# Moving the weight-sign preparation to the scalar engine and the low-half subtraction of the first nine blocks to the GpSimd engine

A Trainium2 kernel in raw Bass, reviewed for correctness before it was run.

## The reference

~~~python
import numpy as np
import jax
import jax.numpy as jnp
def _softmax(x, axis=-1):
    return jax.nn.softmax(x, axis=axis)
def _gelu(x):
    return jax.nn.gelu(x, approximate=True)
def _silu(x):
    return jax.nn.silu(x)
def _sigmoid(x):
    return jax.nn.sigmoid(x)
def _layernorm(x, axis=-1, eps=1e-5):
    m = jnp.mean(x, axis=axis, keepdims=True)
    v = jnp.var(x, axis=axis, keepdims=True)
    return (x - m) / jnp.sqrt(v + eps)
def _scatter_add(tgt, idx, src, axis=0):
    return tgt.at[idx].add(src)
def _segment_sum(src, seg, n):
    return jax.ops.segment_sum(src, seg, n)
kernel_name = 'mk_conv_preact_d2_conv_nchw256_0a9304'
def setup_inputs(seed: int = 0):
    np.random.seed(seed)
    _w = jnp.asarray
    def _rec_inputs():
        import jax
        import jax.numpy as jnp
        _gk = jax.random.key(seed)
        x = -0.0003957 + 1 * jax.random.normal(jax.random.fold_in(_gk, 1), (16, 256, 56, 56), jnp.float32)
        return x
    x = _rec_inputs()
    def _L0_conv_setup():
        import jax, jax.numpy as jnp
        import numpy as np
        GROUPS = 16
        GROUP_SIZE = 16
        K = 3
        KK = K * K
        BN_EPS = 1e-05
        key = jax.random.key(seed)
        ks = jax.random.split(key, 6)
        B, C, H, W = (16, 256, 56, 56)
        mid = C // 4
        x = jax.random.normal(ks[0], (B, C, H, W), dtype=jnp.float32)
        w1 = jax.random.normal(ks[1], (mid, C), dtype=jnp.float32) * (1.0 / np.sqrt(C))
        bn_gamma = jnp.ones((mid,), dtype=jnp.float32)
        bn_beta = jnp.zeros((mid,), dtype=jnp.float32)
        bn_mean = jax.random.normal(ks[2], (mid,), dtype=jnp.float32) * 0.1
        bn_var = jax.random.uniform(ks[3], (mid,), dtype=jnp.float32, minval=0.5, maxval=1.5)
        w2 = jax.random.normal(ks[4], (KK * GROUPS, mid), dtype=jnp.float32) * (1.0 / np.sqrt(mid))
        b2 = jax.random.normal(ks[5], (KK * GROUPS,), dtype=jnp.float32) * 0.01
        return {'x': x, 'w1': w1, 'bn_gamma': bn_gamma, 'bn_beta': bn_beta, 'bn_mean': bn_mean, 'bn_var': bn_var, 'w2': w2, 'b2': b2}
    _L0_conv_all = _L0_conv_setup()
    _L0_conv_in = {k: v for k, v in _L0_conv_all.items() if k in ('w1', 'bn_gamma', 'bn_beta', 'bn_mean', 'bn_var', 'w2', 'b2', )}
    del _L0_conv_all
    def _L1_conv_setup():
        import jax, jax.numpy as jnp
        import numpy as np
        C_OUT, C_IN, K = (256, 256, 3)
        STRIDE, PAD = (1, 1)
        def _binary_conv(x, weights):
            real_w = weights.reshape(C_OUT, C_IN, K, K)
            scale = jax.lax.stop_gradient(jnp.mean(jnp.abs(real_w), axis=(1, 2, 3), keepdims=True))
            bin_no_grad = scale * jnp.sign(real_w)
            clipped = jnp.clip(real_w, -1.0, 1.0)
            bin_w = jax.lax.stop_gradient(bin_no_grad - clipped) + clipped
            return jax.lax.conv_general_dilated(x, bin_w, window_strides=(STRIDE, STRIDE), padding=[(PAD, PAD), (PAD, PAD)], dimension_numbers=('NCHW', 'OIHW', 'NCHW'))
        key = jax.random.key(seed)
        kx, kw = jax.random.split(key)
        x = jax.random.normal(kx, (32, C_IN, 56, 56), dtype=jnp.float32)
        weights = jax.random.uniform(kw, (C_OUT * C_IN * K * K, 1), dtype=jnp.float32) * 0.001
        return {'x': x, 'weights': weights}
    _L1_conv_all = _L1_conv_setup()
    _L1_conv_in = {k: v for k, v in _L1_conv_all.items() if k in ('weights', )}
    del _L1_conv_all
    return {
        "x": x,
        "L0_conv_w1": _L0_conv_in["w1"],
        "L0_conv_bn_gamma": _L0_conv_in["bn_gamma"],
        "L0_conv_bn_beta": _L0_conv_in["bn_beta"],
        "L0_conv_bn_mean": _L0_conv_in["bn_mean"],
        "L0_conv_bn_var": _L0_conv_in["bn_var"],
        "L0_conv_w2": _L0_conv_in["w2"],
        "L0_conv_b2": _L0_conv_in["b2"],
        "L1_conv_weights": _L1_conv_in["weights"],
    }
def reference(x, L0_conv_w1, L0_conv_bn_gamma, L0_conv_bn_beta, L0_conv_bn_mean, L0_conv_bn_var, L0_conv_w2, L0_conv_b2, L1_conv_weights):
    import jax
    import jax.numpy as jnp
    def _L0_conv_ref(x, w1, bn_gamma, bn_beta, bn_mean, bn_var, w2, b2):
        import jax, jax.numpy as jnp
        import numpy as np
        GROUPS = 16
        GROUP_SIZE = 16
        K = 3
        KK = K * K
        BN_EPS = 1e-05
        B, C, H, W = x.shape
        t = jnp.einsum('bchw,oc->bohw', x, w1)
        scale = bn_gamma / jnp.sqrt(bn_var + BN_EPS)
        t = t * scale[None, :, None, None] + (bn_beta - bn_mean * scale)[None, :, None, None]
        t = jax.nn.relu(t)
        weight = jnp.einsum('bchw,oc->bohw', t, w2) + b2[None, :, None, None]
        weight = weight.reshape(B, GROUPS, 1, KK, H, W)
        xp = jnp.pad(x, ((0, 0), (0, 0), (1, 1), (1, 1)))
        patches = jnp.stack([xp[:, :, i:i + H, j:j + W] for i in range(K) for j in range(K)], axis=2)
        patches = patches.reshape(B, GROUPS, GROUP_SIZE, KK, H, W)
        out = (weight * patches).sum(axis=3).reshape(B, C, H, W)
        return out
    def _L1_conv_ref(x, weights):
        import jax, jax.numpy as jnp
        import numpy as np
        C_OUT, C_IN, K = (256, 256, 3)
        STRIDE, PAD = (1, 1)
        def _binary_conv(x, weights):
            real_w = weights.reshape(C_OUT, C_IN, K, K)
            scale = jax.lax.stop_gradient(jnp.mean(jnp.abs(real_w), axis=(1, 2, 3), keepdims=True))
            bin_no_grad = scale * jnp.sign(real_w)
            clipped = jnp.clip(real_w, -1.0, 1.0)
            bin_w = jax.lax.stop_gradient(bin_no_grad - clipped) + clipped
            return jax.lax.conv_general_dilated(x, bin_w, window_strides=(STRIDE, STRIDE), padding=[(PAD, PAD), (PAD, PAD)], dimension_numbers=('NCHW', 'OIHW', 'NCHW'))
        return _binary_conv(x, weights)
    def _gn(v, G=32, eps=1e-5):
        B_, C_, H_, W_ = v.shape
        g = v.reshape(B_, G, C_ // G, H_, W_)
        m = jnp.mean(g, axis=(2, 3, 4), keepdims=True)
        s = jnp.var(g, axis=(2, 3, 4), keepdims=True)
        return ((g - m) / jnp.sqrt(s + eps)).reshape(v.shape)
    def _ln_c(v, eps=1e-6):
        m = jnp.mean(v, axis=1, keepdims=True)
        s = jnp.var(v, axis=1, keepdims=True)
        return (v - m) / jnp.sqrt(s + eps)
    def _ln_t(v, eps=1e-5):
        m = jnp.mean(v, axis=-1, keepdims=True)
        s = jnp.var(v, axis=-1, keepdims=True)
        return (v - m) / jnp.sqrt(s + eps)
    def _to_tokens(v):
        B_, C_, H_, W_ = v.shape
        return v.reshape(B_, C_, H_ * W_).transpose(0, 2, 1)
    def _from_tokens(t, like):
        B_, C_, H_, W_ = like.shape
        return t.transpose(0, 2, 1).reshape(B_, C_, H_, W_)
    x = x + _L0_conv_ref(_gn(x), L0_conv_w1, L0_conv_bn_gamma, L0_conv_bn_beta, L0_conv_bn_mean, L0_conv_bn_var, L0_conv_w2, L0_conv_b2)
    x = x + _L1_conv_ref(_gn(x), L1_conv_weights)
    return x
_drawn_inputs = setup_inputs
def setup_inputs(seed=0):
    import zlib
    import numpy as np
    out = dict(_drawn_inputs(seed))
    spreads = {'L0_conv_bn_gamma': (1.0, 0.2), 'L0_conv_bn_beta': (0.0, 0.1)}
    factors = {'L0_conv_b2': 4.909, 'L1_conv_weights': 8.0}
    for name, (base, spread) in spreads.items():
        noise = np.random.default_rng([zlib.crc32(name.encode()), seed]).standard_normal(out[name].shape)
        drawn = base * np.exp(spread * noise) if base else spread * noise
        out[name] = jnp.asarray(drawn.astype(out[name].dtype))
    for name, factor in factors.items():
        out[name] = (out[name] * factor).astype(out[name].dtype)
    return out
~~~

## The kernel before

This version passed the check below.

Parts that the change does not touch are left out, as marked.

~~~python
from contextlib import ExitStack
import concourse.bass as bass
from concourse import mybir
F32 = mybir.dt.float32
F16 = mybir.dt.float16
ALU = mybir.AluOpType
ACT = mybir.ActivationFunctionType
P = 128
KT = 2
H = W = 56
ROWS = 8
BLK = ROWS * W
NB = H // ROWS
PIX = H * W
HP = H + 2
TAPS = 9
MID = 64
GROUPS = 16
WROWS = 2 * GROUPS
TPT = 3
WT = TAPS // TPT
GN_EPS = 1e-5
BN_EPS = 1e-5
LOSCALE = 2048.0
WSCALE = 32.0
XSCALE = 256.0
W1SCALE = 64.0
RING = 4
SUMS = TAPS - 1
CONV_LAG = 2
PIECES = 8
STEPS = 12
# ... lines 33 to 38 left out
def program(nc, x, w1t, bn, w2t, b2_rows, conv_w, tap_sel, group_avg, identity, half_scale, low_mask, out):
    B = x.shape[0]
    pairs = (B - 4) // 2
    assert B % 2 == 0 and B >= 4
    def iterations(eng, step):
        def fixed(n):
            step(Image(n, n % 2, n < B, n + 1 < B, 1 <= n <= B, 2 <= n, n + 2 < B))
# ... lines 46 to 55 left out
    with ExitStack() as ctx:
        def sb(name, shape, dt=F32):
            return ctx.enter_context(nc.sbuf_tensor(name, shape, dt))
        def sem(name):
            return ctx.enter_context(nc.semaphore(name))
        X = sb("X", [P, 2, KT, PIX])
        X1 = sb("X1", [P, 2, KT, PIX])
        XN = sb("XN", [P, KT, HP, HP])
        HL = sb("HL", [P, 2, HP, KT, HP], F16)
        PROD = sb("PROD", [P, RING, KT, BLK])
        T = sb("T", [P, 2, BLK], F16)
        WH = sb("WH", [TPT * WROWS, 2, BLK], F16)
        WZ = sb("WZ", [TPT * WROWS, 2, WT, BLK], F16)
        CW = sb("CW", [P, 2, KT, TAPS, KT * P], F16)
        XS = sb("XS", [P, 2, KT, BLK], F16)
# ... lines 71 to 75 left out
        SEL = sb("SEL", [TPT * WROWS, TPT, P], F16)
        GAVG = sb("GAVG", [P, P])
        HSC = sb("HSC", [P, 1])
        MASK = sb("MASK", [TPT * WROWS, 1])
        BN = sb("BN", [P, 4])
        BNF = sb("BNF", [P, 9])
        ONES = sb("ONES", [P, 1])
        CSC = sb("CSC", [P, KT])
        JUNK = [sb("JUNK_X", [P, 2, KT * PIX // PIECES], F16), sb("JUNK_X1", [P, 2, KT * BLK], F16)]
        PART = sb("PART", [P, 2, 2, PIECES])
        TOT = sb("TOT", [P, 2, 2])
        AGG = sb("AGG", [P, 2, 2])
        GRP = sb("GRP", [P, 2, 2])
        MSQ = sb("MSQ", [P, 2])
        DIF = sb("DIF", [P, 2])
        VAR = sb("VAR", [P, 2])
        SD = sb("SD", [P, 2])
        RS0 = sb("RS0", [P, 2])
        TMP = sb("TMP", [P, 2])
        NORM = sb("NORM", [P, 2, 2, 2])
        NORM_UP = sb("NORM_UP", [P, 2, 2, 2])
        BACK = sb("BACK", [P, 2, 2])
        PS = ctx.enter_context(nc.psum_tensor("PS", [P, 8, 512], F32))
        HID, WTILE, BCAST, SCR, CONV = 0, 1, 2, 4, 6
        STAT = slice(BLK, BLK + 2)
# ... lines 101 to 135 left out
        CONSTS = 9
        SETUP = 18
        spare = X1[:, 1, :, :].rearrange("p t s -> p (t s)")
        WRAW = spare[:, 0:KT * TAPS * KT * P]
        IDENT = spare[:, KT * TAPS * KT * P:KT * TAPS * KT * P + P]
        LAST = spare[:, KT * TAPS * KT * P + P:KT * TAPS * KT * P + P + KT * BLK].rearrange("p (t s) -> p t s", t=KT)
        W1F = spare[:, KT * TAPS * KT * P + P + KT * BLK:][:, 0:KT * 2 * MID].rearrange("p (t m) -> p t m", t=KT)
        TENSOR_TAPS = (0, 2, 4, 6)
        POOL_TAPS = (1, 3, 5, 7)
        EARLY = NB + CONV_LAG
        def early(g):
            return isinstance(g, int) and g < EARLY
        def sum_banks(g):
            return PS[:, SCR:SCR + KT, 0:BLK] if g < NB else PS[:, CONV:CONV + KT, 0:BLK]
        def rows_of(j):
            return slice(1 + ROWS * j, 1 + ROWS * (j + 1))
        def cols_of(j):
            return slice(BLK * j, BLK * (j + 1))
        def grid(ap):
            return ap.rearrange("p (r c) -> p r c", c=W)
        def conv_block(im, j):
            if j >= CONV_LAG:
                return (im.n - 1, 1 - im.parity, j - CONV_LAG) if im.before else None
            return (im.n - 2, im.parity, j + NB - CONV_LAG) if im.before2 else None
        def last_conv_block(im, j):
            if j >= 1:
                return conv_block(im, j - 1)
            return (im.n - 2, im.parity, NB - 1 - CONV_LAG) if im.before2 else None
        def next_block(im, j):
            if j + 1 < NB:
                return (im.n, im.parity, j + 1) if im.here else None
            return (im.n + 1, 1 - im.parity, 0) if im.after else None
        def norm_block(im, j):
            if j < NB - 2:
                return (im.n, im.parity, j + 2) if im.here else None
            return (im.n + 1, 1 - im.parity, j - (NB - 2)) if im.after else None
        block = ctx.enter_context(nc.Block())
        @block.sync
        def _(sp):
            def image(dram, n):
                return dram[n] if isinstance(n, int) else dram[bass.ds(n, 1)].rearrange("a p t s -> (a p) t s")
            def load_image(src, parity):
                for t in range(KT):
                    sp.dma_start(X[:, parity, t, :], src[:, t, :]).then_inc(x_loaded[t], 16)
            load_image(x_dram[0], 0)
            for dst, src in ((GAVG[:, :], group_avg), (W1F, w1t), (BN[:, :], bn), (W2F[:, :], w2t),
                             (B2[:, 0, :], b2_rows), (SEL[:, :, :], tap_sel), (HSC[:, :], half_scale), (MASK[:, :], low_mask),
                             (IDENT, identity)):
                sp.dma_start(dst, src).then_inc(consts_loaded, 16)
            sp.dma_start(WRAW, conv_w).then_inc(convw_loaded, 16)
            for t in range(KT):
                sp.wait_ge(x_loaded[t], 16)
            load_image(x_dram[1], 1)
            def step(im):
                for j in range(NB):
# ... lines 191 to 197 left out
                    if j == NB - 2 and im.after2:
                        sp.wait_ge(xh_ready, (im.n + 1) * NB)
                        load_image(image(x_dram, im.n + 2), im.parity)
            iterations(sp, step)
            for b in range(NB):
                sp.wait_ge(stored[b], 16 * B)
        @block.gpsimd
        def _(pool):
            pool.memset(HL[:, :, :, :, :].rearrange("p h r t c -> p (h r t c)").bitcast(F32), 0.0).then_inc(border_ready, 1)
            def sum_block_early(g, acc):
                terms = [PROD[:, k % RING, :, :] for k in POOL_TAPS]
                if g > 0:
                    pool.wait_ge(added, g * SUMS)
                pool.wait_ge(prod_done, g * TAPS + POOL_TAPS[1] + 1)
                pool.tensor_tensor(acc, terms[0], terms[1], ALU.add).then_inc(added, 2)
                for i in range(2, len(terms)):
                    pool.wait_ge(added, g * SUMS + i)
                    pool.wait_ge(prod_done, g * TAPS + POOL_TAPS[i] + 1)
                    pool.tensor_tensor(acc, acc, terms[i], ALU.add).then_inc(added, 1)
                pool.wait_ge(added, g * SUMS + len(terms))
                pool.wait_ge(last_ready, g + 1)
                pool.tensor_tensor(acc, acc, LAST, ALU.add).then_inc(added, SUMS - len(terms))
            def step(im):
                if not im.here:
                    return
                n, parity = im.n, im.parity
                for j in range(NB):
                    g = n * NB + j
                    acc = X1[:, parity, :, cols_of(j)]
                    if isinstance(n, int) and (n, j) == (1, 0):
                        pool.wait_ge(abs_summed, 2)
                    if early(g):
                        sum_block_early(g, acc)
                        continue
                    if later(n - 1):
                        pool.wait_ge(stored[j], (n - 1) * 16)
                    for k in range(1, SUMS):
                        if k > 1:
                            pool.wait_ge(added, g * SUMS + k)
                        if k < SUMS - 1:
                            pool.wait_ge(prod_done, g * TAPS + k + 1)
                        else:
                            pool.wait_ge(last_ready, g + 1)
                        pool.tensor_tensor(acc, PROD[:, 0, :, :] if k == 1 else acc, PROD[:, k % RING, :, :], ALU.add
                                           ).then_inc(added, 2 if k == 1 else 1)
            iterations(pool, step)
        @block.scalar
        def _(act):
            def piece_sums(kind, src, piece, before):
                for h, func in enumerate((ACT.Identity, ACT.Square)):
                    junk = JUNK[kind][:, h, :].rearrange("p (a b) -> p a b", b=src.shape[2])
                    if later(before + h - 1):
# ... lines 250 to 252 left out
            def x_piece(n, parity, piece):
                t, quarter = divmod(piece, PIECES // KT)
                if quarter == 0:
                    act.wait_ge(x_loaded[t], (n + 1) * 16)
# ... lines 257 to 259 left out
            def x_piece_sum(piece):
                t, quarter = divmod(piece, PIECES // KT)
                if quarter == 0:
                    act.wait_ge(x_loaded[t], 16)
                size = KT * PIX // PIECES
                if piece >= 2:
                    act.wait_ge(sums_ready[0], 2 * (piece - 1))
                act.activation(JUNK[0][:, piece % 2, :], X[:, 0, t, quarter * size:(quarter + 1) * size], ACT.Identity,
                               accum_out=PART[:, 0, 0, piece:piece + 1]).then_inc(sums_ready[0], 2)
            def x1_piece(n, parity, b):
# ... lines 270 to 273 left out
            def normalise(n, parity, b):
                if b == 0 or (b == 1 and isinstance(n, int) and n == 0):
                    act.wait_ge(chain[0], (n + 1) * STEPS)
                last_reader = (n - 1) * NB + min(b + 1, NB - 1) + 1
                if later(last_reader):
                    act.wait_ge(prod_done, last_reader * TAPS)
                act.activation(XN[:, :, rows_of(b), 1:1 + W],
                               X[:, parity, :, cols_of(b)].rearrange("p t (r c) -> p t r c", c=W), ACT.Identity,
                               bias=NORM_UP[:, 0, parity, 1:2], scale=NORM_UP[:, 0, parity, 0:1]).then_inc(xn_ready, 1)
            def normalise_high(n, parity, b):
                if later(n * NB + b):
                    act.wait_ge(hidden_done, n * NB + b)
                act.activation(XS[:, 0, :, :], X[:, parity, :, cols_of(b)], ACT.Identity, bias=NORM_UP[:, 0, parity, 1:2],
                               scale=NORM_UP[:, 0, parity, 0:1]).then_inc(xh_ready, 1)
            def hidden(g, buf):
                act.wait_ge(hidden_done, g + 1)
                if later(g - 1):
                    act.wait_ge(tile_done, (g - 1) * WT)
                act.activation(T[:, buf, :], PS[:, HID, 0:BLK], ACT.Relu, bias=BNF[:, 5:6], scale=BNF[:, 8:9]
                               ).then_inc(u_ready, 1)
                low = PS[MID:P, HID, 0:BLK]
                act.wait_ge(u_ready, 2 * g + 1)
                act.activation(low, low, ACT.Relu, bias=BNF[MID:P, 7:8], scale=BNF[MID:P, 6:7]).then_inc(u_ready, 1)
            def high(g, i, buf):
                act.wait_ge(tile_done, g * WT + i + 1)
                if later(g * WT + i - 1):
                    act.wait_ge(z_ready, g * WT + i - 1)
                act.activation(WH[:, buf, :], PS[0:TPT * WROWS, WTILE, 0:BLK], ACT.Identity,
                               bias=B2[:, 2, i:i + 1], scale=MASK[:, :]).then_inc(high_ready, 1)
            def split(n, parity, b, slot):
                if b == 0:
# ... lines 305 to 308 left out
                act.wait_ge(last_ready, slot)
                last_reader = (n - 1) * NB + min(b + 1, NB - 1) + 1
                if later(last_reader):
                    act.wait_ge(conv_done, last_reader * KT)
                src = X1[:, parity, :, cols_of(b)]
                act.activation(PS[:, SCR:SCR + KT, 0:BLK], src, ACT.Identity, bias=NORM_UP[:, 1, parity, 1:2],
                               scale=NORM_UP[:, 1, parity, 0:1])
                act.activation(HL[:, 0, rows_of(b), :, 1:1 + W].rearrange("p r t c -> p t r c"),
                               src.rearrange("p t (r c) -> p t r c", c=W), ACT.Identity,
                               bias=NORM[:, 1, parity, 1:2], scale=NORM[:, 1, parity, 0:1]).then_inc(split_ready, 1)
            def root(kind, n):
                act.wait_ge(chain[kind], n * STEPS + 6)
                act.activation(SD[:, kind:kind + 1], VAR[:, kind:kind + 1], ACT.Sqrt).then_inc(sd_ready[kind], 1)
            act.wait_ge(ones_ready, 1)
            act.activation(SD[:, 1:2], ONES[:, :], ACT.Sqrt)
            for piece in range(PIECES):
                x_piece_sum(piece)
            act.wait_ge(consts_ready, 1)
            act.activation(BNF[:, 1:2], BNF[:, 0:1], ACT.Sqrt).then_inc(bn_sqrt, 1)
            root(0, 0)
# ... lines 329 to 337 left out
            def step(im):
                for j in range(NB):
                    nxt = next_block(im, j)
                    slot = min(im.n * NB + j, B * NB) if isinstance(im.n, int) else im.n * NB + j
                    if nxt:
                        n, parity, b = nxt
# ... lines 344 to 347 left out
                    if im.before and j >= 1:
                        split(im.n - 1, 1 - im.parity, j if j > 1 else 0, slot)
                    if norm_block(im, j):
                        normalise(*norm_block(im, j))
                        normalise_high(*norm_block(im, j))
                    if im.before and j == 1:
                        split(im.n - 1, 1 - im.parity, 1, slot)
# ... lines 355 to 360 left out
                    if 2 * j < PIECES and im.after:
                        for piece in (2 * j, 2 * j + 1):
                            x_piece(im.n + 1, 1 - im.parity, piece)
                    if nxt:
                        high(g, 1, (buf + 1) % 2)
                    if j == 0 and im.before:
                        root(1, im.n - 1)
                    if j == 4 and im.after:
                        root(0, im.n + 1)
                    if j == 4 and isinstance(im.n, int) and im.n == 0:
                        act.wait_ge(signs_ready, 3 * KT * TAPS)
                        act.activation(WRAW, WRAW, ACT.Abs).then_inc(abs_ready, 1)
            iterations(act, step)
        @block.vector
        def _(dve):
            def link(ins, kind, value):
                ins.then_inc(chain[kind], 1)
                dve.wait_ge(chain[kind], value)
            def channel_stats(kind, n):
                pieces = PIECES if kind == 0 else NB
                dve.wait_ge(sums_ready[kind], (n + 1) * pieces * 2)
                link(dve.tensor_reduce(TOT[:, kind, :], PART[:, kind, :, 0:pieces], mybir.AxisListType.X, ALU.add),
                     kind, n * STEPS + 1)
                dve.tensor_scalar(AGG[:, kind, :], TOT[:, kind, :], 1.0 / (KT * PIX), None, ALU.mult
                                  ).then_inc(chain[kind], 1)
            def group_variance(kind, n):
                s = n * STEPS
                one = slice(kind, kind + 1)
                dve.wait_ge(group_sum[kind], n + 1)
                link(dve.tensor_copy(GRP[:, kind, :], PS[:, HID, STAT]), kind, s + 3)
                link(dve.tensor_tensor(MSQ[:, one], GRP[:, kind, 0:1], GRP[:, kind, 0:1], ALU.mult), kind, s + 4)
                link(dve.tensor_tensor(DIF[:, one], GRP[:, kind, 1:2], MSQ[:, one], ALU.subtract), kind, s + 5)
                dve.tensor_scalar(VAR[:, one], DIF[:, one], 0.0, GN_EPS, ALU.max, ALU.add).then_inc(chain[kind], 1)
            def scale_and_bias(kind, n, parity):
                s = n * STEPS
                one = slice(kind, kind + 1)
                scale, bias = NORM[:, kind, parity, 0:1], NORM[:, kind, parity, 1:2]
                dve.wait_ge(sd_ready[kind], n + 1)
                link(dve.reciprocal(RS0[:, one], SD[:, one]), kind, s + 7)
                link(dve.scalar_tensor_tensor(out=TMP[:, one], in0=RS0[:, one], scalar=RS0[:, one], in1=VAR[:, one],
                                              op0=ALU.mult, op1=ALU.mult), kind, s + 8)
                link(dve.tensor_scalar(MSQ[:, one], TMP[:, one], -0.5, 1.5, ALU.mult, ALU.add), kind, s + 9)
                link(dve.tensor_tensor(scale, RS0[:, one], MSQ[:, one], ALU.mult), kind, s + 10)
                link(dve.scalar_tensor_tensor(out=bias, in0=GRP[:, kind, 0:1], scalar=-1.0, in1=scale,
                                              op0=ALU.mult, op1=ALU.mult), kind, s + 11)
                if kind == 0:
                    dve.scalar_tensor_tensor(out=BACK[:, parity, 0:1], in0=VAR[:, one], scalar=1.0 / XSCALE, in1=scale,
                                             op0=ALU.mult, op1=ALU.mult)
                    dve.tensor_copy(BACK[:, parity, 1:2], GRP[:, kind, 0:1])
                dve.tensor_scalar(NORM_UP[:, kind, parity, :], NORM[:, kind, parity, :], LOSCALE if kind else XSCALE,
                                  None, ALU.mult).then_inc(chain[kind], 1)
            def ring(g, k):
                if early(g):
                    if k in TENSOR_TAPS:
                        if k >= RING:
                            dve.wait_ge(tensor_added, g * len(TENSOR_TAPS) + (k - RING) // 2 + 1)
                    else:
                        count = g * SUMS + POOL_TAPS.index(k) - RING // 2 + 1 if k >= RING else (
# ... lines 419 to 423 left out
            def product(g, parity, j, k):
                dve.wait_ge(bcast_done, g * TAPS + k + 1)
                di, dj = divmod(k, 3)
                shifted = XN[:, :, ROWS * j + di:ROWS * j + di + ROWS, dj:dj + W]
                weights = grid(PS[:, BCAST + (parity + j + k) % 2, 0:BLK])
                if k == TAPS - 1 and early(g):
                    dst = LAST
                elif k == TAPS - 1:
# ... lines 432 to 435 left out
                if k == TAPS // 2:
                    for t in range(KT):
                        ins = dve.scalar_tensor_tensor(out=dst[:, t], in0=weights, scalar=BACK[:, parity, 0:1],
                                                       in1=shifted[:, t], op0=ALU.add, op1=ALU.mult)
                else:
                    both = weights.rearrange("p (t r) c -> p t r c", t=1).to_broadcast([P, KT, ROWS, W])
                    ins = dve.tensor_tensor(dst, both, shifted, ALU.mult)
                ins.then_inc(prod_done, 1)
            def final_term(g, parity, dst, part):
                dve.wait_ge(prod_done, (g + 1) * TAPS)
                dve.scalar_tensor_tensor(out=dst, in0=part, scalar=BACK[:, parity, 1:2], in1=dst, op0=ALU.add, op1=ALU.add
                                         ).then_inc(last_ready, 1)
            def normalised_low(n, b):
                dve.wait_ge(xh_ready, n * NB + b + 1)
                dve.tensor_tensor(XS[:, 1, :, :].rearrange("p t (r c) -> p t r c", c=W), XN[:, :, rows_of(b), 1:1 + W],
                                  XS[:, 0, :, :].rearrange("p t (r c) -> p t r c", c=W), ALU.subtract
                                  ).then_inc(xl_ready, 1)
            def low_activations(g, buf):
                dve.wait_ge(u_ready, 2 * g + 2)
                low = T[MID:P, buf, :]
                dve.scalar_tensor_tensor(out=low, in0=low, scalar=-LOSCALE, in1=PS[MID:P, HID, 0:BLK],
                                         op0=ALU.mult, op1=ALU.add).then_inc(t_ready, 1)
            def low_rows(g, i, buf):
                dve.wait_ge(high_ready, g * WT + i + 1)
                dve.scalar_tensor_tensor(out=WZ[:, buf, i, :], in0=PS[0:TPT * WROWS, WTILE, 0:BLK], scalar=B2[:, 1, i:i + 1],
                                         in1=WH[:, (buf + i) % 2, :], op0=ALU.add, op1=ALU.subtract).then_inc(z_ready, 1)
            def low_half(n, b):
                dve.wait_ge(split_ready, n * NB + b + 1)
                for t in range(KT):
                    ins = dve.scalar_tensor_tensor(out=HL[:, 1, rows_of(b), t, 1:1 + W], in0=HL[:, 0, rows_of(b), t, 1:1 + W],
                                                   scalar=-LOSCALE, in1=grid(PS[:, SCR + t, 0:BLK]), op0=ALU.mult, op1=ALU.add)
                ins.then_inc(low_ready, 1)
            def residual(n, parity, b, t):
                dve.wait_ge(conv_done, (n * NB + b) * KT + t + 1)
                o = X1[:, parity, t, cols_of(b)]
                dve.scalar_tensor_tensor(out=o, in0=PS[:, CONV + t, 0:BLK], scalar=CSC[:, t:t + 1], in1=o,
                                         op0=ALU.mult, op1=ALU.add).then_inc(final_done, 1)
            def setup(ins, value=None):
                ins.then_inc(consts_ready, 1)
                if value:
                    dve.wait_ge(consts_ready, value)
            dve.memset(ONES[:, :], 1.0).then_inc(ones_ready, 1)
            dve.memset(XN[:, :, :, :], 0.0).then_inc(border_ready, 1)
            for piece in range(PIECES):
                t, quarter = divmod(piece, PIECES // KT)
                if quarter == 0:
                    dve.wait_ge(x_loaded[t], 16)
                size = KT * PIX // PIECES
                src = X[:, 0, t, quarter * size:(quarter + 1) * size]
                dve.scalar_tensor_tensor(out=X1[:, 0, t, quarter * size:(quarter + 1) * size], in0=src, scalar=1.0, in1=src,
                                         op0=ALU.mult, op1=ALU.mult, accum_out=PART[:, 0, 1, piece:piece + 1]
                                         ).then_inc(squares_ready, 1)
            dve.wait_ge(consts_loaded, 16 * CONSTS)
            setup(dve.tensor_scalar(BNF[:, 0:1], BN[:, 3:4], BN_EPS, None, ALU.add))
            setup(dve.tensor_scalar(W2F[:, :], W2F[:, :], WSCALE, None, ALU.mult), 2)
            setup(dve.tensor_copy(W2[:, 0, :], W2F[:, :]), 3)
            setup(dve.tensor_tensor(W2D[:, :], W2F[:, :], W2[:, 0, :], ALU.subtract), 4)
            setup(dve.tensor_scalar(W2[:, 1, :], W2D[:, :], HSC[:, :], None, ALU.mult))
            setup(dve.tensor_scalar(W2[:, 0, :], W2[:, 0, :], HSC[:, :], None, ALU.mult))
            setup(dve.tensor_scalar(B2[:, 1, :], B2[:, 0, :], WSCALE, None, ALU.mult), 7)
            setup(dve.tensor_scalar(B2[:, 2, :], B2[:, 1, :], MASK[:, :], None, ALU.mult))
            setup(dve.tensor_scalar(W1F, W1F, W1SCALE, None, ALU.mult), 9)
            setup(dve.tensor_copy(W1[:, 0, :, :], W1F), 10)
            setup(dve.tensor_tensor(W1[:, 1, :, :], W1F, W1[:, 0, :, :], ALU.subtract))
            dve.wait_ge(squares_ready, PIECES)
            channel_stats(0, 0)
            dve.wait_ge(bn_sqrt, 1)
            setup(dve.reciprocal(BNF[:, 2:3], BNF[:, 1:2]), 12)
            setup(dve.tensor_tensor(BNF[:, 3:4], BN[:, 0:1], BNF[:, 2:3], ALU.mult), 13)
            setup(dve.tensor_tensor(BNF[:, 4:5], BN[:, 2:3], BNF[:, 3:4], ALU.mult), 14)
            setup(dve.tensor_tensor(BNF[:, 5:6], BN[:, 1:2], BNF[:, 4:5], ALU.subtract), 15)
            setup(dve.tensor_scalar(BNF[:, 8:9], BNF[:, 3:4], 1.0 / (XSCALE * W1SCALE), None, ALU.mult))
            setup(dve.tensor_scalar(BNF[:, 6:7], BNF[:, 3:4], LOSCALE / (XSCALE * W1SCALE), None, ALU.mult))
            setup(dve.tensor_scalar(BNF[:, 7:8], BNF[:, 5:6], LOSCALE, None, ALU.mult))
            group_variance(0, 0)
            scale_and_bias(0, 0, 0)
            normalised_low(0, 0)
            low_activations(0, 0)
            normalised_low(0, 1)
            low_rows(0, 0, 0)
            def take_signs(c):
                if c == 0:
                    dve.wait_ge(convw_loaded, 16)
                t, k = divmod(c, TAPS)
                wraw = WRAW[:, c * KT * P:(c + 1) * KT * P]
                hi, lo = CW[:, 0, t, k, :], CW[:, 1, t, k, :]
                dve.tensor_scalar(hi, wraw, 0.0, None, ALU.is_lt).then_inc(signs_ready, 1)
                dve.wait_ge(signs_ready, 3 * c + 1)
                dve.scalar_tensor_tensor(out=hi, in0=wraw, scalar=0.0, in1=hi, op0=ALU.is_gt,
                                         op1=ALU.subtract).then_inc(signs_ready, 1)
                dve.wait_ge(signs_ready, 3 * c + 2)
                dve.tensor_scalar(lo, hi, 1.0 / LOSCALE, None, ALU.mult).then_inc(signs_ready, 1)
            def channel_scales():
                dve.wait_ge(abs_summed, 2)
                for t in range(KT):
                    ins = dve.tensor_scalar(CSC[:, t:t + 1], PS[:, CONV + t, 0:1], 1.0 / (KT * P * TAPS), None, ALU.mult)
                ins.then_inc(scales_ready, 1)
            def step(im):
                n, parity = im.n, im.parity
                for j in range(NB):
                    nxt = next_block(im, j)
                    if nxt:
                        next_g, buf = nxt[0] * NB + nxt[2], (nxt[1] + nxt[2]) % 2
                    for k in range(TAPS):
                        if im.here:
                            g = n * NB + j
                            if k == 0:
                                dve.wait_ge(xn_ready, n * NB + min(j + 1, NB - 1) + 1)
                            if k < TAPS - 1:
                                ring(g, k)
                            if k == TAPS - 1 and early(g) and g > 0:
                                dve.wait_ge(added, g * SUMS)
                            split_so_far = (n - 1) * NB + (j + 1 if j else 0)
                            if k == TAPS - 1 and not early(g) and later(split_so_far):
                                dve.wait_ge(low_ready, split_so_far)
                            product(g, parity, j, k)
                        if isinstance(n, int) and n == 0 and 1 <= j <= 4 and k % 2 == 1:
                            for c in range(5 * (j - 1) + k // 2, min(5 * (j - 1) + k // 2 + (k == 7) + 1, KT * TAPS)):
                                take_signs(c)
                        if isinstance(n, int) and (n, j, k) == (1, 0, 0):
                            channel_scales()
                        if k == 0 and j == 1 and im.before:
                            scale_and_bias(1, n - 1, 1 - parity)
                        if k == 0 and im.here:
                            low_rows(g, 1, (parity + j) % 2)
                        if k == 1 and last_conv_block(im, j):
                            residual(*last_conv_block(im, j), 1)
                        if k == 2 and nxt:
# ... lines 564 to 567 left out
                            low_rows(g, 2, (parity + j) % 2)
                        if k == 4 and j >= 1 and im.before:
                            low_half(n - 1, j if j > 1 else 0)
                        if k == 5 and conv_block(im, j):
                            residual(*conv_block(im, j), 0)
                        if k == 6 and nxt:
                            low_rows(next_g, 0, buf)
                        if k == 7 and j == 1 and im.before:
                            low_half(n - 1, 1)
                        if k == 7 and norm_block(im, j):
                            normalised_low(norm_block(im, j)[0], norm_block(im, j)[2])
                        if k == 7 and j == 4 and im.after:
                            group_variance(0, n + 1)
                        if k == 6 and j == 0 and im.before:
                            channel_stats(1, n - 1)
                        if k == 8 and j == 0 and im.before:
                            group_variance(1, n - 1)
                        if k == 8 and im.here and early(g):
                            dve.wait_ge(tensor_added, (g + 1) * len(TENSOR_TAPS))
                            final_term(g, parity, LAST, sum_banks(g))
                        elif k == 8 and im.here:
# ... lines 589 to 593 left out
        def _(pe):
            HIDDEN_PASSES = [(h, t, hx) for h, hx in ((0, 0), (1, 0), (0, 1)) for t in range(KT)]
            def hidden(n, b):
                g = n * NB + b
                pe.wait_ge(xl_ready, g + 1)
                if later(g):
                    pe.wait_ge(t_ready, g)
                for i, (h, t, hx) in enumerate(HIDDEN_PASSES):
                    ins = pe.matmul(PS[:, HID, 0:BLK], W1[:, h, t, :], XS[:, hx, t, :],
                                    start=i == 0, stop=i == len(HIDDEN_PASSES) - 1)
                ins.then_inc(hidden_done, 1)
            def weight_tile(g, i, buf):
# ... lines 606 to 621 left out
            MIDDLE = TAPS // 2
            tile_order = [(t, k, h) for t in range(KT) for k in range(TAPS) if k != MIDDLE for h in range(2)]
            tile_order = [(0, MIDDLE, 0), (0, MIDDLE, 1)] + tile_order + [(KT - 1, MIDDLE, 0), (KT - 1, MIDDLE, 1)]
            conv_order = [(o, t, k, h) for o in range(KT) for t, k, h in tile_order]
            per_tap = len(conv_order) // TAPS
            def convolve(n, b, part):
                for o, t, k, h in conv_order[per_tap * part:per_tap * (part + 1)]:
                    first, last = (t, k, h) == tile_order[0], (t, k, h) == tile_order[-1]
                    if first and o == 0 and isinstance(n, int) and (n, b) == (0, 0):
                        pe.wait_ge(last_ready, EARLY)
                    if first and o == 0:
                        pe.wait_ge(low_ready, n * NB + min(b + 1, NB - 1) + 1)
                    if first and later((n * NB + b) * KT + o - 1):
                        pe.wait_ge(final_done, (n * NB + b) * KT + o - 1)
                    di, dj = divmod(k, 3)
                    r0 = 1 if b == 0 and di == 0 else 0
                    r1 = ROWS - 1 if b == NB - 1 and di == 2 else ROWS
                    c0, c1 = (1 if dj == 0 else 0), (W - 1 if dj == 2 else W)
                    ins = pe.matmul(grid(PS[:, CONV + o, 0:BLK])[:, r0:r1, c0:c1], CW[:, h, t, k, P * o:P * (o + 1)],
                                    HL[:, h, ROWS * b + di + r0:ROWS * b + di + r1, t, dj + c0:dj + c1],
                                    start=first, stop=last)
                    if last:
                        ins.then_inc(conv_done, 1)
            def sum_weights(o, k):
                if o == 0 and k == 0:
                    pe.wait_ge(ones_ready, 1)
                    pe.wait_ge(abs_ready, 1)
                wabs = WRAW.rearrange("p (t k o) -> p t k o", k=TAPS, o=KT * P)
                for t in range(KT):
                    ins = pe.matmul(PS[:, CONV + o, 0:1], wabs[:, t, k, P * o:P * (o + 1)], ONES[:, :],
                                    start=(t, k) == (0, 0), stop=(t, k) == (KT - 1, TAPS - 1))
                if k == TAPS - 1:
                    ins.then_inc(abs_summed, 1)
            def group_average(kind, n):
                pe.wait_ge(chain[kind], n * STEPS + 2)
                pe.matmul(PS[:, HID, STAT], GAVG[:, :], AGG[:, kind, :], start=True, stop=True).then_inc(group_sum[kind], 1)
# ... lines 658 to 673 left out
            def step(im):
                n, parity = im.n, im.parity
                for j in range(NB):
                    nxt = next_block(im, j)
                    for k in range(TAPS):
                        if im.here:
                            broadcast(n * NB + j, (parity + j) % 2, k)
                        if im.here and early(n * NB + j) and k - 2 in TENSOR_TAPS:
                            add_product(n * NB + j, k - 2, 0)
                            if k == TAPS - 1:
                                add_product(n * NB + j, k - 2, 1)
                        if im.here and early(n * NB + j) and k - 3 in TENSOR_TAPS:
                            add_product(n * NB + j, k - 3, 1)
                        c = conv_block(im, j)
# ... lines 688 to 711 left out
def kernel(x, L0_conv_w1, L0_conv_bn_gamma, L0_conv_bn_beta, L0_conv_bn_mean, L0_conv_bn_var, L0_conv_w2,
# ... lines 713 to 717 left out
    B, C = x.shape[:2]
# ... lines 719 to 730 left out
    low_mask = np.tile(np.repeat(np.float32([0.0, 1.0]), GROUPS), TPT)[:, None]
# ... lines 732 to 746 left out
    aps = [nc.dram_tensor(k, a.shape, mybir.dt.from_np(a.dtype), kind="ExternalInput").ap() for k, a in arrays.items()]
    out = nc.dram_tensor("out_dram", (B, C, PIX), F32, kind="ExternalOutput").ap()
# ... lines 749 to 752 left out
~~~

## The change

The change takes start-up work off the vector engine while the first image is processed. The binary convolution weights (sign, sign/2048 and absolute value) are now made on the scalar engine in five parts, one per block of image 0, with `Sign`, `Identity` and `Abs` activations. The fp16 remainder of the normalised input, `XN - XS[0]`, is made on GpSimd between its partial sums for the early blocks, and stays on the vector engine for the prologue and for all later blocks. The semaphores that publish these results keep their meaning, and the tensor engine's wait on the absolute weights becomes five.

~~~diff
--- before.py
+++ after.py
@@ -168,8 +168,12 @@
         def norm_block(im, j):
             if j < NB - 2:
                 return (im.n, im.parity, j + 2) if im.here else None
             return (im.n + 1, 1 - im.parity, j - (NB - 2)) if im.after else None
+        def normalised_low(eng, n, b):
+            eng.wait_ge(xh_ready, n * NB + b + 1)
+            eng.tensor_tensor(XS[:, 1, :, :].rearrange("p t (r c) -> p t r c", c=W), XN[:, :, rows_of(b), 1:1 + W],
+                              XS[:, 0, :, :].rearrange("p t (r c) -> p t r c", c=W), ALU.subtract).then_inc(xl_ready, 1)
         block = ctx.enter_context(nc.Block())
         @block.sync
         def _(sp):
             def image(dram, n):
@@ -203,9 +207,9 @@
                 sp.wait_ge(stored[b], 16 * B)
         @block.gpsimd
         def _(pool):
             pool.memset(HL[:, :, :, :, :].rearrange("p h r t c -> p (h r t c)").bitcast(F32), 0.0).then_inc(border_ready, 1)
-            def sum_block_early(g, acc):
+            def sum_block_early(g, acc, normalised):
                 terms = [PROD[:, k % RING, :, :] for k in POOL_TAPS]
                 if g > 0:
                     pool.wait_ge(added, g * SUMS)
                 pool.wait_ge(prod_done, g * TAPS + POOL_TAPS[1] + 1)
@@ -213,8 +217,10 @@
                 for i in range(2, len(terms)):
                     pool.wait_ge(added, g * SUMS + i)
                     pool.wait_ge(prod_done, g * TAPS + POOL_TAPS[i] + 1)
                     pool.tensor_tensor(acc, acc, terms[i], ALU.add).then_inc(added, 1)
+                    if i == 2:
+                        normalised_low(pool, normalised[0], normalised[2])
                 pool.wait_ge(added, g * SUMS + len(terms))
                 pool.wait_ge(last_ready, g + 1)
                 pool.tensor_tensor(acc, acc, LAST, ALU.add).then_inc(added, SUMS - len(terms))
             def step(im):
@@ -226,9 +232,9 @@
                     acc = X1[:, parity, :, cols_of(j)]
                     if isinstance(n, int) and (n, j) == (1, 0):
                         pool.wait_ge(abs_summed, 2)
                     if early(g):
-                        sum_block_early(g, acc)
+                        sum_block_early(g, acc, norm_block(im, j))
                         continue
                     if later(n - 1):
                         pool.wait_ge(stored[j], (n - 1) * 16)
                     for k in range(1, SUMS):
@@ -315,8 +321,18 @@
                                scale=NORM_UP[:, 1, parity, 0:1])
                 act.activation(HL[:, 0, rows_of(b), :, 1:1 + W].rearrange("p r t c -> p t r c"),
                                src.rearrange("p t (r c) -> p t r c", c=W), ACT.Identity,
                                bias=NORM[:, 1, parity, 1:2], scale=NORM[:, 1, parity, 0:1]).then_inc(split_ready, 1)
+            SIGN_PARTS = ((0, 4), (4, 8), (8, 12), (12, 15), (15, 18))
+            def signs(i):
+                part = slice(SIGN_PARTS[i][0] * KT * P, SIGN_PARTS[i][1] * KT * P)
+                if i == 0:
+                    act.wait_ge(convw_loaded, 16)
+                hi, lo = (CW[:, h, :, :, :].rearrange("p t k o -> p (t k o)")[:, part] for h in range(2))
+                act.activation(hi, WRAW[:, part], ACT.Sign).then_inc(signs_ready, 1)
+                act.wait_ge(signs_ready, 2 * i + 1)
+                act.activation(lo, hi, ACT.Identity, scale=1.0 / LOSCALE).then_inc(signs_ready, 1)
+                act.activation(WRAW[:, part], WRAW[:, part], ACT.Abs).then_inc(abs_ready, 1)
             def root(kind, n):
                 act.wait_ge(chain[kind], n * STEPS + 6)
                 act.activation(SD[:, kind:kind + 1], VAR[:, kind:kind + 1], ACT.Sqrt).then_inc(sd_ready[kind], 1)
             act.wait_ge(ones_ready, 1)
@@ -366,11 +382,10 @@
                     if j == 0 and im.before:
                         root(1, im.n - 1)
                     if j == 4 and im.after:
                         root(0, im.n + 1)
-                    if j == 4 and isinstance(im.n, int) and im.n == 0:
-                        act.wait_ge(signs_ready, 3 * KT * TAPS)
-                        act.activation(WRAW, WRAW, ACT.Abs).then_inc(abs_ready, 1)
+                    if isinstance(im.n, int) and im.n == 0 and j < len(SIGN_PARTS):
+                        signs(j)
             iterations(act, step)
         @block.vector
         def _(dve):
             def link(ins, kind, value):
@@ -444,13 +459,8 @@
             def final_term(g, parity, dst, part):
                 dve.wait_ge(prod_done, (g + 1) * TAPS)
                 dve.scalar_tensor_tensor(out=dst, in0=part, scalar=BACK[:, parity, 1:2], in1=dst, op0=ALU.add, op1=ALU.add
                                          ).then_inc(last_ready, 1)
-            def normalised_low(n, b):
-                dve.wait_ge(xh_ready, n * NB + b + 1)
-                dve.tensor_tensor(XS[:, 1, :, :].rearrange("p t (r c) -> p t r c", c=W), XN[:, :, rows_of(b), 1:1 + W],
-                                  XS[:, 0, :, :].rearrange("p t (r c) -> p t r c", c=W), ALU.subtract
-                                  ).then_inc(xl_ready, 1)
             def low_activations(g, buf):
                 dve.wait_ge(u_ready, 2 * g + 2)
                 low = T[MID:P, buf, :]
                 dve.scalar_tensor_tensor(out=low, in0=low, scalar=-LOSCALE, in1=PS[MID:P, HID, 0:BLK],
@@ -508,24 +518,12 @@
             setup(dve.tensor_scalar(BNF[:, 6:7], BNF[:, 3:4], LOSCALE / (XSCALE * W1SCALE), None, ALU.mult))
             setup(dve.tensor_scalar(BNF[:, 7:8], BNF[:, 5:6], LOSCALE, None, ALU.mult))
             group_variance(0, 0)
             scale_and_bias(0, 0, 0)
-            normalised_low(0, 0)
+            normalised_low(dve, 0, 0)
             low_activations(0, 0)
-            normalised_low(0, 1)
+            normalised_low(dve, 0, 1)
             low_rows(0, 0, 0)
-            def take_signs(c):
-                if c == 0:
-                    dve.wait_ge(convw_loaded, 16)
-                t, k = divmod(c, TAPS)
-                wraw = WRAW[:, c * KT * P:(c + 1) * KT * P]
-                hi, lo = CW[:, 0, t, k, :], CW[:, 1, t, k, :]
-                dve.tensor_scalar(hi, wraw, 0.0, None, ALU.is_lt).then_inc(signs_ready, 1)
-                dve.wait_ge(signs_ready, 3 * c + 1)
-                dve.scalar_tensor_tensor(out=hi, in0=wraw, scalar=0.0, in1=hi, op0=ALU.is_gt,
-                                         op1=ALU.subtract).then_inc(signs_ready, 1)
-                dve.wait_ge(signs_ready, 3 * c + 2)
-                dve.tensor_scalar(lo, hi, 1.0 / LOSCALE, None, ALU.mult).then_inc(signs_ready, 1)
             def channel_scales():
                 dve.wait_ge(abs_summed, 2)
                 for t in range(KT):
                     ins = dve.tensor_scalar(CSC[:, t:t + 1], PS[:, CONV + t, 0:1], 1.0 / (KT * P * TAPS), None, ALU.mult)
@@ -548,11 +546,8 @@
                             split_so_far = (n - 1) * NB + (j + 1 if j else 0)
                             if k == TAPS - 1 and not early(g) and later(split_so_far):
                                 dve.wait_ge(low_ready, split_so_far)
                             product(g, parity, j, k)
-                        if isinstance(n, int) and n == 0 and 1 <= j <= 4 and k % 2 == 1:
-                            for c in range(5 * (j - 1) + k // 2, min(5 * (j - 1) + k // 2 + (k == 7) + 1, KT * TAPS)):
-                                take_signs(c)
                         if isinstance(n, int) and (n, j, k) == (1, 0, 0):
                             channel_scales()
                         if k == 0 and j == 1 and im.before:
                             scale_and_bias(1, n - 1, 1 - parity)
@@ -573,10 +568,10 @@
                         if k == 6 and nxt:
                             low_rows(next_g, 0, buf)
                         if k == 7 and j == 1 and im.before:
                             low_half(n - 1, 1)
-                        if k == 7 and norm_block(im, j):
-                            normalised_low(norm_block(im, j)[0], norm_block(im, j)[2])
+                        if k == 7 and norm_block(im, j) and not early(n * NB + j):
+                            normalised_low(dve, norm_block(im, j)[0], norm_block(im, j)[2])
                         if k == 7 and j == 4 and im.after:
                             group_variance(0, n + 1)
                         if k == 6 and j == 0 and im.before:
                             channel_stats(1, n - 1)
@@ -644,9 +639,9 @@
                         ins.then_inc(conv_done, 1)
             def sum_weights(o, k):
                 if o == 0 and k == 0:
                     pe.wait_ge(ones_ready, 1)
-                    pe.wait_ge(abs_ready, 1)
+                    pe.wait_ge(abs_ready, 5)
                 wabs = WRAW.rearrange("p (t k o) -> p t k o", k=TAPS, o=KT * P)
                 for t in range(KT):
                     ins = pe.matmul(PS[:, CONV + o, 0:1], wabs[:, t, k, P * o:P * (o + 1)], ONES[:, :],
                                     start=(t, k) == (0, 0), stop=(t, k) == (KT - 1, TAPS - 1))
~~~

## The check

The check is the build for the chip, then a run in the instruction-level simulator with its race detector on. The run must end, and the outputs must be finite and agree with the reference within bounds. The ways it can end:

A. it passes
B. a data race: two accesses to the same memory (SBUF, PSUM or DRAM) that nothing orders, a PSUM bank conflict among them
C. a semaphore race: a wait that different increments can meet, or an increment or clear that is not ordered with a wait and can change what the wait sees
D. deadlock or hang: instructions wait on each other for ever, whether the build finds the cycle, the simulator stops, or the run times out
E. NaN or inf turns up in an output or on the way
F. wrong values: finite, but they differ from the reference by more than the check allows
G. a read of memory that was never written or still holds another tile's data, or an access out of bounds
H. the build refuses the kernel: no space, an operand or instruction that the hardware rules do not allow, or a check of the builder such as low-precision accumulation
I. the chip stops the program with an error

## The review, before the run

**`xl_ready`, now incremented by two engines.** This is the riskiest place, because a wait could be met by the wrong increment.
- The vector engine gives counts 1 and 2 in the prologue (blocks 0 and 1).
- `early(g)` holds for g = 0..8, so GpSimd makes blocks 2..10, counts 3..11. The `if i == 2` branch runs once per block, and `norm_block` is never None there.
- The vector engine resumes at g = 9 with block 11, count 12. The guard `not early(n * NB + j)` is the exact complement, so no block is missed or doubled.
- Order: `normalised_low` for block G waits for `xh_ready` G+1. `normalise_high` waits for `hidden_done` G, and `hidden(G-1)` waits for `xl_ready` G. Each increment is therefore ordered behind the previous one by explicit waits, across the engine changes too.

**XS.**
- `XS[:, 1]` is rewritten for block G only after `hidden(G-1)` has read it, by the same chain.
- `XS[:, 0]` is rewritten for G+1 only after `hidden_done` G+1, which needs GpSimd's read to have ended.

**XN.** **XN.** GpSimd now reads `rows_of(b)`, and `normalise` of the next image overwrites it after a wait on `prod_done`. That wait covers products of block b. They need broadcasts, hence weight tiles, hence `hidden(b)`, hence GpSimd's `xl_ready`. The read is ordered. The data read is interior only and was written by `normalise` before `normalise_high` on the same engine.

**Deadlock through GpSimd.**
- The last product-slot add of block g now waits for `xh_ready` of block g+2.
- Product 7 needs only `added` at `g * SUMS + 2`, which the first add supplies, so the vector engine still reaches k = 7 and 8.
- At g = 5 the block is (1, 0), whose normalise waits for `chain[0]` at 24. The old code needed that before the vector engine's k = 7 of the same block, and nothing there needs the delayed add.
- The first vector-engine consumer of the delayed add is product 3 of block g+1, while that block is early too. In the old order that already came after the same `xh_ready` wait. No new cycle arises.

**Signs.**
- The parts (0,4), (4,8), (8,12), (12,15), (15,18) cover 18 taps of 256 columns, 4608 in all. The flattened `CW[:, h]` has the same (t, k, o) order as WRAW.
- `signs_ready` stands at 2i before part i; `Sign` makes it 2i+1, and the wait asks for that. Only the scalar engine increments it.
- The wait also finishes the `Sign` read before `Abs` overwrites WRAW in place.
- `abs_ready` gets five increments, and `pe.wait_ge(abs_ready, 5)` needs all of them.
- `convw_loaded` is waited for at part 0, and its DMA is issued before the sync engine's waits.

**CW read by the tensor engine.** The old order came from the vector engine through `last_ready`. Now `abs_ready` 5 follows every `lo` write in scalar-engine order, and `sum_weights` precedes `convolve`. `low_ready` behind `split_ready` gives a second path.

**X1 reuse.** GpSimd writes X1[:, 1] at (1, 0) only after `abs_summed` 2, which follows all `Abs` writes and reads.

**PSUM.** The new work touches no PSUM. `hidden` may start sooner. The vector-engine work it no longer follows through `xl_ready`, between products 5 and 7, does not touch the HID bank. `t_ready` still protects that bank. `group_variance(0, ...)` already came after the `xl_ready` increment in the old order, so that increment never protected its read.

**Build and numerics.**
- GpSimd subtracts fp32 and fp16 SBUF operands into fp16, with three free dimensions, as the vector engine did.
- The Trainium skill's ScalarE page lists sign and abs among the functions of tightest error budget.
- Signs of 1 and 0 and the scale 2^-11 are exact in fp16. A zero weight should give zero, as before.

**Least trust:** the two-engine `xl_ready` hand-over at block 11, with the part of `ring` for g = 9 not shown. The `hidden_done` chain closes it without `ring`. What remains is whether the build takes the mixed-dtype GpSimd operation and `Sign`.

Chances: A 86%, B 5%, C 3%, D 2%, E 0.5%, F 1%, G 0.5%, H 1.5%, I 0.5%.
Forecast: A.

## The result

The version passed the check.

## Why

The pass fits the waits in the printed code.

**`xl_ready` with two writers.** GpSimd calls `normalised_low(pool, ...)` once per early block, at `if i == 2`. In `step`, the vector engine calls it only under `not early(n * NB + j)`. With `EARLY = NB + CONV_LAG` = 9, the counts are:
- 1 and 2 from the vector engine's prologue;
- 3 to 11 from GpSimd, for blocks 2 to 10;
- 12 onward from the vector engine, starting with block 11.

One chain orders consecutive increments. The subtraction for block G waits for `xh_ready` G+1. `normalise_high` waits for `hidden_done` G. Tensor-engine `hidden` for block G-1 waits for `xl_ready` G. At the hand-over, count 12 therefore cannot come before count 11, though different engines make them.

The same chain protects both halves of `XS`. `XS[:, 1]` is rewritten after the matmuls that read it, and `XS[:, 0]` after the subtraction that reads it.

Without the guard, both engines would handle block 2 and the second increment could bring the count to 4. That could release `hidden` for block 3 before its remainder existed. This was not run.

**GpSimd's new wait.** It stands after the add that brings `added` to `g * SUMS + 3`. By the printed `count` line, the vector engine's products 5 and 7 need only +1 and +2, and the first add gives +2. The vector engine can therefore finish product 7 while GpSimd waits.

At g = 5 the wait reaches back to `chain[0]` at 24, which the vector engine supplies. The earlier version passed with the same wait on the vector engine at k = 7. The supplying `scale_and_bias` call must therefore come before that point in vector order.

Placing the subtraction ahead of the first add would have made product 5 wait for it too. Whether that closes a cycle depends on a call in lines left out. This was not run.

**Signs.** Each part adds two to `signs_ready`, so `act.wait_ge(signs_ready, 2 * i + 1)` needs every earlier increment and this part's `Sign`. That orders the read of `WRAW` before the in-place `Abs`. Keeping the old factor of three would ask for 4 at i = 1, where only 3 can exist, and the scalar engine would stop. This was not run.

**`abs_ready`.** Five `Abs` instructions increment it, and `pe.wait_ge(abs_ready, 5)` needs all five. A wait left at 1 would by itself cover only the first part's `Abs`. The drawn weights are never negative, so `Abs` would change no value. The output comparison would not find that slip. This was not run.

**CW.** All `lo` writes precede the fifth `Abs` in scalar order. The Trainium skill's page on PSUM states that the ScalarE queue is strictly first in, first out. The tensor engine waits for that fifth `Abs` before the sums, and `convolve` also waits for `low_ready`, which follows later scalar work.

**Not settled.**
- The weights come from `jax.random.uniform` times positive factors. `Sign` of a negative weight was never exercised, and an exact zero may not have been drawn.
- The place of tensor-engine `hidden` and `sum_weights` in `step`, and the `ring` branch for k below `RING`, are in lines left out. For these the pass is the evidence.
- Nothing shows whether the change saves time.

## On a chip

The pass leaves open what `Sign` returns for a zero weight on silicon: the Trainium skill's page on activation tables says ±0 takes a per-function special result, and nothing shown gives its value. The mixed fp32 and fp16 subtraction on GpSimd was also not run on a chip, and nothing shown states its rounding there.

## The review in hindsight

The forecast was right. The deciding step was following `xl_ready` through `xh_ready` and `hidden_done`. It showed that consecutive increments are ordered even when the engine changes at block 11. Counting the guard and the `i == 2` branch as exact complements closed the other half.

The deadlock section also did real work. It used the printed ring count to show that product 7 needs only the first add, and it used the earlier passing version to place the `chain[0]` supplier.

One line was weaker: "A zero weight should give zero, as before." The old code got zero from two comparisons and a subtraction. The new code gets it from an activation table, and no printed line gives that table's value at zero.

The review also did not say that `setup_inputs` draws only non-negative `L1_conv_weights`, though its "Signs of 1 and 0" leaves out -1. The sign path is therefore tested almost entirely at 1, and `Abs` changes no value. The reference shows this, and it makes the value check weak evidence for that part.

## What to carry to other kernels

When work moves to another engine but keeps its semaphore, list which engine makes each count and, unless every wait needs all of them, find what orders each consecutive pair made by different engines, above all at the hand-over. When a new wait is put inside a producer's sequence, check which increments stand before it and whether the engine it waits for needs a later one. Read how the inputs are drawn: non-negative weights leave a sign or absolute-value path almost untested by values.
